# A change to a kernel

A Trainium2 kernel in Tile for eight cores. Each change is traced through the code before it is run; then its result is given, and at the end why.

## The inputs

From the reference program:

~~~python
kernel_name = 'mk_seq_preln_d1_jaxref_r4_b1bb38'
~~~

The reference program's inputs, by name, type and shape, before any split over the cores:

~~~text
L0_attn_q_x: bfloat16 [4, 2048, 256]
L0_attn_ln1_w: bfloat16 [256]
L0_attn_ln1_b: bfloat16 [256]
L0_attn_wq: bfloat16 [256, 256]
L0_attn_bq: bfloat16 [256]
L0_attn_wk: bfloat16 [256, 256]
L0_attn_bk: bfloat16 [256]
L0_attn_wv: bfloat16 [256, 256]
L0_attn_bv: bfloat16 [256]
L0_attn_wo: bfloat16 [256, 256]
L0_attn_bo: bfloat16 [256]
L0_attn_ln2_w: bfloat16 [256]
L0_attn_ln2_b: bfloat16 [256]
L0_attn_fc_w: bfloat16 [256, 1024]
L0_attn_fc_b: bfloat16 [1024]
L0_attn_proj_w: bfloat16 [1024, 256]
L0_attn_proj_b: bfloat16 [256]
L0_ffn_gate_w: bfloat16 [8, 256]
L0_ffn_gate_b: bfloat16 [8]
L0_ffn_expert_w: bfloat16 [8, 256, 256]
L0_ffn_expert_b: bfloat16 [8, 256]
~~~

## The kernel

This version passes the check below.

~~~python
import numpy as np
import concourse.bass as bass
from concourse import mybir
from concourse.libnrt import PhysicalAddress, get_dma_mask_from_physical, logical_to_physical_core_id
BF = mybir.dt.bfloat16
F32 = mybir.dt.float32
U32 = mybir.dt.uint32
ALU = mybir.AluOpType
ACTF = mybir.ActivationFunctionType
AX = mybir.AxisListType
PE = mybir.EngineType.PE
NB = 4
NR = 8
TOK = 256
EPS = 1e-5
BIG = float(2.0 ** 120)
def input_shard_spec():
    return {"L0_attn_q_x": (None, ("core_a", "core_b", "hbm"), None)}
def _pattern():
    pat = np.zeros((128, 2, 8), np.float32)
    for p in range(128):
        b = p % 32 - 16
        if 0 <= b < 8:
            pat[p, 1, b] = 1.0
            pat[p, 0, :] = -BIG
            pat[p, 0, b] = 0.0
    return pat
def kernel(tc, ins, outs):
    nc = tc.nc
    g = {k.replace("L0_", ""): v for k, v in ins.items()}
    x_d = g["attn_q_x"]
    out_d = outs[0]
    V, S, P, T = nc.vector, nc.scalar, nc.gpsimd, nc.tensor
    ident_d = nc.inline_tensor(np.eye(128, dtype=np.float32), name="ident_c")
    pat_d = nc.inline_tensor(_pattern().reshape(128, 16), name="pat_c")
    fT_dram = [nc.dram_tensor(f"fT_s{b}", [4, 128, TOK], BF) for b in range(NB)]
    v_dram = [nc.dram_tensor(f"v_s{b}", [16, 8, 32, 17], BF) for b in range(NB)]
    a_dram = [nc.dram_tensor(f"a_s{b}", [16, 8, 32, 16], BF) for b in range(NB)]
    with (
        tc.sbuf_pool(name="const", bufs=1) as cp,
        tc.sbuf_pool(name="work", bufs=3) as wp,
        tc.sbuf_pool(name="keep", bufs=1) as kp,
        tc.psum_pool(name="ps", bufs=8) as pp,
    ):
        def psum(dt=F32):
            return pp.tile([128, 512 if dt == F32 else 1024], dt, name="ps", tag="ps")
        Y = nc.sync
        xs = [kp.tile([128, 2, 256], BF, name=f"x{b}") for b in range(NB)]
        def load_x(b):
            Y.dma_start(out=xs[b][:], in_=x_d[b, :, :].rearrange("(p t) d -> p t d", t=2))
        identf = cp.tile([128, 128], F32, name="identf")
        pat32 = cp.tile([128, 2, 8], F32, name="pat32")
        wq_s = cp.tile([128, 2, 3, 256], BF, name="wqkv_raw")
        def col(eng, name, k):
            t = cp.tile([128, k], BF, name=name + "_col")
            eng.dma_start(out=t[:], in_=g[name][:].rearrange("(k p) -> p k", p=128))
            return t
        wo = cp.tile([128, 2, 256], BF, name="wo")
        bo = cp.tile([128, 256], BF, name="bo")
        brow = cp.tile([1, 3, 256], BF, name="brow")
        pb_bc = cp.tile([128, 256], BF, name="pb_bc")
        def wload(eng, i, n):
            eng.dma_start(out=wq_s[:, :, i, :], in_=g["attn_" + n][:, :].rearrange("(k p) n -> p k n", p=128))
        load_x(0)
        ln1w = col(Y, "attn_ln1_w", 2)
        S.dma_start(out=identf[:], in_=ident_d[:, :])
        wload(S, 0, "wq")
        load_x(1)
        wload(S, 1, "wk")
        Y.dma_start(out=pat32[:], in_=pat_d[:, :].rearrange("p (a b) -> p a b", a=2))
        ln1b = col(S, "attn_ln1_b", 2)
        load_x(2)
        wload(S, 2, "wv")
        load_x(3)
        for i, n in enumerate(("bq", "bk", "bv")):
            Y.dma_start(out=brow[:, i, :], in_=g["attn_" + n][:].unsqueeze(0))
        fc_raw = cp.tile([128, 2, 1024], BF, name="fc_raw")
        pj = cp.tile([128, 8, 256], BF, name="pj")
        ew = cp.tile([128, 8, 2, 256], BF, name="ew_raw")
        gw = cp.tile([8, 256], BF, name="gw")
        gb = cp.tile([1, 8], BF, name="gb")
        eb = cp.tile([128, 8, 256], BF, name="eb")
        vecs = {}
        def mid_loads():
            Y.dma_start(out=wo[:], in_=g["attn_wo"][:, :].rearrange("(k p) n -> p k n", p=128))
            Y.dma_start(out=bo[0:1, :], in_=g["attn_bo"][:].unsqueeze(0))
            Y.dma_start(out=fc_raw[:], in_=g["attn_fc_w"][:, :].rearrange("(k p) n -> p k n", p=128))
        def late_loads():
            Y.dma_start(out=pj[:], in_=g["attn_proj_w"][:, :].rearrange("(k p) n -> p k n", p=128))
            Y.dma_start(out=ew[:], in_=g["ffn_expert_w"][:, :, :].rearrange("e (k p) d -> p e k d", p=128))
            Y.dma_start(out=pb_bc[:], in_=g["attn_proj_b"][:].partition_broadcast(128))
            vecs["ln2w"] = col(Y, "attn_ln2_w", 2)
            vecs["ln2b"] = col(Y, "attn_ln2_b", 2)
            vecs["fcb"] = col(Y, "attn_fc_b", 8)
            Y.dma_start(out=eb[0:1], in_=g["ffn_expert_b"][:, :].unsqueeze(0))
            Y.dma_start(out=gw[:], in_=g["ffn_gate_w"][:, :])
            Y.dma_start(out=gb[:], in_=g["ffn_gate_b"][:].unsqueeze(0))
        neg1 = cp.tile([128, 1], F32, name="neg1")
        V.memset(neg1[:], -1.0)
        warm = cp.tile([128, 1], F32, name="warm")
        S.activation(out=warm[:], in_=neg1[:], func=ACTF.Exp)
        zero = cp.tile([128, 256], BF, name="zero")
        V.memset(zero[:], 0.0)
        ps = psum()
        for _ in range(26):
            T.matmul(ps[:, 0:256], lhsT=zero[:, 0:128], rhs=zero[:], start=True, stop=True)
        expo = cp.tile([128, 4], F32, name="expo")
        V.memset(expo[:, 0:2], -0.5)
        V.memset(expo[:, 2:4], 0.5)
        ones_row = cp.tile([128, 256], BF, name="ones_row")
        V.memset(ones_row[:], 0.0)
        V.memset(ones_row[0:1, :], 1.0)
        ones32 = cp.tile([1, 128], F32, name="ones32")
        V.memset(ones32[:], 1.0)
        V.memset(bo[:], 0.0)
        brow2 = cp.tile([128, 3, 256], BF, name="brow2")
        V.memset(brow2[:], 0.0)
        pat = cp.tile([128, 2, 8], BF, name="pat")
        ident = cp.tile([128, 128], BF, name="ident")
        ln1w32 = cp.tile([128, 2], F32, name="ln1w32")
        QK = [kp.tile([128, 2, 16, 64], BF, name=f"QK{b}") for b in range(NB)]
        vs = [kp.tile([128, 16, 2, 17], BF, name=f"v{b}") for b in range(NB)]
        def fill_pattern(b, eng):
            for i in range(2):
                eng.tensor_copy(
                    out=QK[b][:, i, :, :].rearrange("p h (n a) -> p h n a", n=8),
                    in_=pat[:, i, :].unsqueeze(1).unsqueeze(3).to_broadcast([128, 16, 8, 8]),
                )
            eng.memset(vs[b][:, :, :, 16:17], 1.0)
        wqkv = cp.tile([128, 2, 3, 256], BF, name="wqkv")
        def scale_w(i):
            for k in range(2):
                if i < 1:
                    V.tensor_scalar(out=wqkv[:, k, i], in0=wq_s[:, k, i], scalar1=ln1w32[:, k : k + 1], scalar2=None, op0=ALU.mult)
                else:
                    S.activation(out=wqkv[:, k, i], in_=wq_s[:, k, i], func=ACTF.Copy, scale=ln1w32[:, k : k + 1])
        def brows():
            for i in range(3):
                ps = psum()
                T.matmul(ps[0:1, 0:256], lhsT=ln1b[:, 0:1], rhs=wq_s[:, 0, i, :], start=True, stop=False)
                T.matmul(ps[0:1, 0:256], lhsT=ln1b[:, 1:2], rhs=wq_s[:, 1, i, :], start=False, stop=True)
                V.scalar_tensor_tensor(
                    out=brow2[0:1, i, :], in0=ps[0:1, 0:256], scalar=1.0 if i < 2 else 0.0, in1=brow[:, i, :],
                    op0=ALU.add, op1=ALU.add)
        fcw = cp.tile([128, 2, 1024], BF, name="fcw")
        fcb2 = cp.tile([128, 8], F32, name="fcb2")
        ewT = cp.tile([128, 2, 8, 256], BF, name="ewT")
        gwT = cp.tile([128, 2, 8], F32, name="gwT")
        gb256 = cp.tile([1, 8], F32, name="gb256")
        ln2w32 = cp.tile([128, 2], F32, name="ln2w32")
        def setup_fc():
            V.tensor_copy(out=ln2w32[:], in_=vecs["ln2w"][:])
            for k in range(2):
                V.tensor_scalar(out=fcw[:, k], in0=fc_raw[:, k], scalar1=ln2w32[:, k : k + 1], scalar2=None, op0=ALU.mult)
            ps = psum()
            for m in range(8):
                for k in range(2):
                    T.matmul(ps[:, m : m + 1], lhsT=fc_raw[:, k, m * 128 : (m + 1) * 128], rhs=vecs["ln2b"][:, k : k + 1],
                             start=(k == 0), stop=(k == 1))
            yield
            V.tensor_tensor(out=fcb2[:], in0=ps[:, 0:8], in1=vecs["fcb"][:], op=ALU.add)
            ps = psum(BF)
            for k in range(2):
                T.transpose(ps[:, k * 8 : (k + 1) * 8], gw[:, k * 128 : (k + 1) * 128], ident[0:8, 0:8])
            yield
            V.tensor_copy(out=gwT[:].rearrange("p k e -> p (k e)"), in_=ps[:, 0:16])
            V.tensor_scalar(out=gb256[:], in0=gb[:], scalar1=float(TOK), scalar2=None, op0=ALU.mult)
        def setup_ew(e2):
            ps = psum(BF)
            pv = ps[:].rearrange("p (e k o) -> p e k o", e=2, k=2)
            for e in range(2):
                for ok in range(2):
                    for dk in range(2):
                        T.transpose(pv[:, e, dk, ok * 128 : (ok + 1) * 128],
                                    ew[:, e2 * 2 + e, ok, dk * 128 : (dk + 1) * 128], ident[:])
                yield
            S.copy(out=ewT[:, :, e2 * 2 : e2 * 2 + 2, :].rearrange("p k e o -> p e k o"), in_=pv)
        def stats(src, tag):
            st = wp.tile([128, 2, 6], F32, name="st", tag=tag + "st")
            mv = wp.tile([128, 2, 2], F32, name="mv", tag=tag + "mv", bufs=4)
            for t in range(2):
                V.bn_stats(out=st[:, t, :], in_=src[:, t, :])
            for t in range(2):
                V.bn_aggr(out=mv[:, t, :], in_=st[:, t, :])
            return mv
        def rstd(mv, tag, two=False):
            n = 2 if two else 1
            u = wp.tile([128, n, 2], F32, name="u", tag=tag + "u")
            r = wp.tile([128, n, 2], F32, name="r", tag=tag, bufs=4)
            if two:
                w = wp.tile([128, 2], F32, name="w", tag=tag + "w")
                V.tensor_scalar(out=u[:, 0, :], in0=mv[:, :, 1], scalar1=1.0 + EPS, scalar2=EPS * EPS, op0=ALU.mult, op1=ALU.add)
                V.tensor_scalar(out=w[:], in0=mv[:, :, 1], scalar1=EPS, scalar2=None, op0=ALU.add)
                V.reciprocal(out=w[:], in_=w[:])
                V.tensor_tensor(out=u[:, 1, :], in0=u[:, 0, :], in1=w[:], op=ALU.mult)
            else:
                V.tensor_scalar(out=u[:, 0, :], in0=mv[:, :, 1], scalar1=EPS, scalar2=None, op0=ALU.add)
            P.tensor_tensor(out=r[:], in0=u[:], in1=expo[:, 0 : 2 * n].rearrange("p (a b) -> p a b", b=2), op=ALU.pow)
            return r
        def apply_ln(src, mv, r, z):
            for t in range(2):
                V.tensor_scalar(out=z[:, t, :], in0=src[:, t, :], scalar1=mv[:, t, 0:1], scalar2=r[:, 0, t : t + 1],
                                op0=ALU.subtract, op1=ALU.mult)
        def transp(zz):
            ps = psum(BF)
            pv = ps[:, 0:512].rearrange("p (k c) -> p k c", k=2)
            for t in range(2):
                for k in range(2):
                    T.transpose(pv[:, k, t * 128 : (t + 1) * 128], zz(t, k), ident[:])
            return pv
        def flat(t):
            return t[:].rearrange("p t n -> p (t n)")
        def batch(b):
            mv, r12 = ln1[b]
            z = wp.tile([128, 2, 256], BF, name="z", tag="z", bufs=4)
            apply_ln(xs[b], mv, r12, z)
            yield
            ps = transp(lambda t, k: z[:, t, k * 128 : (k + 1) * 128])
            yield
            zT = wp.tile([128, 2, 256], BF, name="zT", tag="zT")
            S.copy(out=zT[:], in_=ps)
            yield
            fT = wp.tile([128, 4, 256], BF, name="fT", tag="fT")
            def qk_mm(i):
                ps = psum()
                for m in range(2):
                    o = ps[:, m * 256 : (m + 1) * 256]
                    for k in range(2):
                        T.matmul(o, lhsT=wqkv[:, k, i, m * 128 : (m + 1) * 128],
                                 rhs=zT[:, k, :].rearrange("p (n j g) -> p j n g", n=8, j=4), start=(k == 0), stop=False)
                    T.matmul(o, lhsT=brow2[:, i, m * 128 : (m + 1) * 128], rhs=ones_row[:, 0:256], start=False, stop=True)
                return ps
            def qk_exp(ps):
                e = wp.tile([128, 512], BF, name="e", tag="e")
                S.activation(out=e[:], in_=ps[:], func=ACTF.Exp, bias=neg1[:])
                return e
            def qk_elu(i, e, ps):
                V.scalar_tensor_tensor(out=fT[:, 2 * i : 2 * i + 2, :].rearrange("p m c -> p (m c)"), in0=e[:], scalar=1.0,
                                       in1=ps[:], op0=ALU.min, op1=ALU.max)
            q_ps = qk_mm(0)
            yield
            e0 = qk_exp(q_ps)
            k_ps = qk_mm(1)
            yield
            qk_elu(0, e0, q_ps)
            e1 = qk_exp(k_ps)
            v_ps = psum()
            for t in range(2):
                o = v_ps[:, t * 256 : (t + 1) * 256]
                for k in range(2):
                    T.matmul(o, lhsT=zT[:, k, t * 128 : (t + 1) * 128], rhs=wqkv[:, k, 2, :], start=(k == 0), stop=False)
                T.matmul(o, lhsT=ones_row[:, 0:128], rhs=brow2[:, 2, :], start=False, stop=True)
            yield
            qk_elu(1, e1, k_ps)
            S.copy(out=vs[b][:, :, :, 0:16].rearrange("p h t e -> p t h e"),
                   in_=v_ps[:].rearrange("p (t h e) -> p t h e", t=2, h=16))
            yield
            Y.dma_start(out=fT_dram[b][:, :, :].rearrange("i p c -> p i c"), in_=fT[:])
            Y.dma_start(out=v_dram[b][:].rearrange("h (t n) s e -> (n s) (h t) e", t=2),
                        in_=vs[b][:].rearrange("p h t e -> p (h t) e"))
            for _ in range(DMA_W):
                yield
            for j in range(4):
                Y.dma_start(
                    out=QK[b][32 * j : 32 * j + 16].rearrange("d i h c -> d (i h) c"),
                    in_=fT_dram[b][:, :, j * 64 : (j + 1) * 64].rearrange("i (h d) c -> d (i h) c", d=16))
            Vg = wp.tile([128, 32, 17], BF, name="Vg", tag="Vg")
            Y.dma_start(out=Vg[:], in_=v_dram[b][:].rearrange("h n s e -> (h n) s e"))
            yield
            xr = kp.tile([128, 2, 256], BF, name=f"xr{b}")
            P.tensor_tensor(out=xr[:], in0=xs[b][:], in1=pb_bc[:].unsqueeze(1).to_broadcast([128, 2, 256]), op=ALU.add)
            for _ in range(DMA_W):
                yield
            A = wp.tile([128, 32, 16], BF, name="A", tag="A")
            sps, sms, ops = {}, {}, {}
            def stage1(js, i):
                for j in js:
                    sps[j * 2 + i] = psum()
                for gg in range(4):
                    c0 = i * 4 + gg
                    for j in js:
                        T.matmul(sps[j * 2 + i][:, gg * 128 : (gg + 1) * 128],
                                 lhsT=QK[b][32 * j : 32 * j + 24, 1].rearrange("p h (n a) -> p (h n) a", a=8)[:, :, c0],
                                 rhs=QK[b][32 * j : 32 * j + 24, 0].rearrange("p h (n a) -> p (h n) a", a=8)[:, :, c0], start=True, stop=True,
                                 tile_position=(32 * j, 0))
            def mask(js, i):
                for j in js:
                    u = j * 2 + i
                    sm = sms[u] = wp.tile([128, 512], BF, name="sm", tag="sm", bufs=8)
                    if u in (2, 3, 6):
                        V.tensor_scalar(out=sm[:], in0=sps[u][:], scalar1=0.0, scalar2=None, op0=ALU.max)
                    else:
                        S.activation(out=sm[:], in_=sps[u][:], func=ACTF.Relu)
            def stage2(js, i):
                for j in js:
                    u = j * 2 + i
                    if u // 4 not in ops:
                        ops[u // 4] = psum()
                    for gg in range(4):
                        gi = u * 4 + gg
                        T.matmul(ops[u // 4][:, (gi % 16) * 17 : (gi % 16) * 17 + 17],
                                 lhsT=sms[u][:, gg * 128 : (gg + 1) * 128], rhs=Vg[:, gi, :], start=True, stop=True)
            def norm(hf):
                ov = ops[hf][:, 0 : 16 * 17].rearrange("p (g e) -> p g e", e=17)
                dn = wp.tile([128, 16, 1], F32, name="dn", tag="dn")
                V.tensor_scalar(out=dn[:], in0=ov[:, :, 16:17], scalar1=1e-6, scalar2=None, op0=ALU.add)
                V.reciprocal(out=dn[:], in_=dn[:])
                V.tensor_tensor(out=A[:, hf * 16 : (hf + 1) * 16, :], in0=ov[:, :, 0:16],
                                in1=dn[:].to_broadcast([128, 16, 16]), op=ALU.mult)
            parts = [((0, 1), 0), ((0, 1), 1), ((2, 3), 0), ((2, 3), 1)]
            for i in range(7):
                if i < 4:
                    stage1(*parts[i])
                if 1 <= i < 5:
                    mask(*parts[i - 1])
                if 2 <= i < 6:
                    stage2(*parts[i - 2])
                if i == 4:
                    norm(0)
                if i == 6:
                    norm(1)
                yield
            Y.dma_start(out=a_dram[b][:].rearrange("h n s e -> (h n) s e"), in_=A[:])
            for _ in range(DMA_W):
                yield
            at = wp.tile([128, 2, 256], BF, name="at", tag="at")
            for t in range(2):
                Y.dma_start(out=at[:, t, :].rearrange("p (h e) -> p h e", h=16),
                            in_=a_dram[b][:, 4 * t : 4 * t + 4].rearrange("h n s e -> (n s) h e"))
            for _ in range(DMA_W):
                yield
            ps = transp(lambda t, k: at[:, t, k * 128 : (k + 1) * 128])
            yield
            tT = wp.tile([128, 2, 256], BF, name="tT", tag="tT")
            S.copy(out=tT[:], in_=ps)
            yield
            ps = psum()
            for t in range(2):
                o = ps[:, t * 256 : (t + 1) * 256]
                for k in range(2):
                    T.matmul(o, lhsT=tT[:, k, t * 128 : (t + 1) * 128], rhs=wo[:, k, :], start=(k == 0), stop=False)
                T.matmul(o, lhsT=ones_row[:, 0:128], rhs=bo[:], start=False, stop=True)
            yield
            xp = wp.tile([128, 2, 256], BF, name="xp", tag="xp")
            for t in range(2):
                V.scalar_tensor_tensor(out=xp[:, t, :], in0=z[:, t, :], scalar=r12[:, 1, t : t + 1],
                                       in1=ps[:, t * 256 : (t + 1) * 256], op0=ALU.mult, op1=ALU.add)
            mv = stats(xp, "b")
            r = rstd(mv, "r3")
            xs_ = wp.tile([128, 2, 256], BF, name="xs_", tag="xs_")
            P.tensor_tensor(out=xs_[:], in0=xp[:], in1=xr[:], op=ALU.add)
            yield
            yield
            hz = wp.tile([128, 2, 256], BF, name="hz", tag="hz")
            apply_ln(xp, mv, r, hz)
            yield
            ps = transp(lambda t, k: hz[:, t, k * 128 : (k + 1) * 128])
            yield
            hT = wp.tile([128, 2, 256], BF, name="hT", tag="hT")
            S.copy(out=hT[:], in_=ps)
            yield
            gl = wp.tile([128, 8, 256], BF, name="gl", tag="gl")
            fps = {}
            for m2 in range(5):
                if m2 < 4:
                    ps = fps[m2] = psum()
                    for mm in range(2):
                        m = m2 * 2 + mm
                        for k in range(2):
                            T.matmul(ps[:, mm * 256 : (mm + 1) * 256], lhsT=fcw[:, k, m * 128 : (m + 1) * 128], rhs=hT[:, k, :],
                                     start=(k == 0), stop=(k == 1))
                if m2 >= 1:
                    for mm in range(2):
                        m = m2 * 2 - 2 + mm
                        S.activation(out=gl[:, m, :], in_=fps[m2 - 1][:, mm * 256 : (mm + 1) * 256], func=ACTF.Gelu,
                                     bias=fcb2[:, m : m + 1])
                yield
            ps = psum()
            for t in range(2):
                for m in range(8):
                    T.matmul(ps[:, t * 256 : (t + 1) * 256], lhsT=gl[:, m, t * 128 : (t + 1) * 128], rhs=pj[:, m, :],
                             start=(m == 0), stop=(m == 7))
                yield
            x1 = kp.tile([128, 2, 256], BF, name=f"x1_{b}")
            V.tensor_tensor(out=flat(x1), in0=ps[:], in1=flat(xs_), op=ALU.add)
            mv = stats(x1, "c")
            r = rstd(mv, "r4")
            yield
            yield
            y = wp.tile([128, 2, 256], BF, name="y", tag="y")
            apply_ln(x1, mv, r, y)
            yield
            ps = transp(lambda t, k: y[:, t, k * 128 : (k + 1) * 128])
            yield
            ys = wp.tile([128, 2], F32, name="ys", tag="ys")
            yT = wp.tile([128, 2, 256], BF, name="yT", tag="yT", bufs=4)
            for k in range(2):
                S.activation(out=yT[:, k, :], in_=ps[:, k, :], func=ACTF.Copy, accum_out=ys[:, k : k + 1])
            yield
            ps = psum()
            for k in range(2):
                T.matmul(ps[0:1, 0:8], lhsT=ys[:, k : k + 1], rhs=gwT[:, k, :], start=(k == 0), stop=(k == 1))
            yield
            mine = wp.tile([1, 8], F32, name="mine", tag="mine")
            V.tensor_tensor(out=mine[:], in0=ps[0:1, 0:8], in1=gb256[:], op=ALU.add)
            send_gate(b, mine)
            for _ in range(GATE_W):
                yield
            ps = psum()
            T.matmul(ps[:, 0:64], lhsT=ones32[:], rhs=every[b][:].rearrange("p r e -> p (r e)"), start=True, stop=True)
            yield
            L = wp.tile([128, 8], F32, name="L", tag="L")
            V.tensor_reduce(out=L[:], in_=ps[:, 0:64].rearrange("p (r e) -> p e r", r=8), axis=AX.X, op=ALU.add)
            m8 = wp.tile([128, 8], F32, name="m8", tag="m8")
            V.max(out=m8[:], in_=L[:])
            ix = wp.tile([128, 8], U32, name="ix", tag="ix")
            V.max_index(out=ix[:], in_max=m8[:], in_values=L[:])
            d = wp.tile([128, 1], F32, name="d", tag="d")
            V.tensor_tensor(out=d[:], in0=m8[:, 0:1], in1=m8[:, 1:2], op=ALU.subtract)
            yield
            er = [nc.values_load(ix[0:1, r : r + 1], engines=[PE], min_val=0, max_val=7) for r in range(2)]
            th = wp.tile([128, 1], F32, name="th", tag="th")
            S.activation(out=th[:], in_=d[:], func=ACTF.Tanh, scale=0.5 / 2048.0)
            yield
            gt = wp.tile([128, 2], F32, name="gt", tag="gt")
            V.tensor_scalar(out=gt[:, 0:1], in0=th[:], scalar1=0.5, scalar2=0.5, op0=ALU.mult, op1=ALU.add)
            V.tensor_scalar(out=gt[:, 1:2], in0=th[:], scalar1=-0.5, scalar2=0.5, op0=ALU.mult, op1=ALU.add)
            gps = {}
            acc = x1
            for r in range(3):
                if r < 2:
                    ps = gps[r] = psum()
                    for t in range(2):
                        o = ps[:, t * 256 : (t + 1) * 256]
                        for k in range(2):
                            T.matmul(o, lhsT=yT[:, k, t * 128 : (t + 1) * 128],
                                     rhs=ewT[:, k, bass.ds(er[r], 1), :].rearrange("p e o -> p (e o)"),
                                     start=(k == 0), stop=False)
                        T.matmul(o, lhsT=ones_row[:, 0:128], rhs=eb[:, bass.ds(er[r], 1), :].rearrange("p e o -> p (e o)"),
                                 start=False, stop=True)
                if r >= 1:
                    G = wp.tile([128, 2, 256], BF, name="G", tag="G")
                    S.activation(out=flat(G), in_=gps[r - 1][:], func=ACTF.Gelu)
                    nx = wp.tile([128, 2, 256], BF, name="nx", tag=f"nx{r}")
                    V.scalar_tensor_tensor(out=flat(nx), in0=flat(G), scalar=gt[:, r - 1 : r], in1=flat(acc),
                                           op0=ALU.mult, op1=ALU.add)
                    acc = nx
                yield
            send_out(b, acc)
        def setup():
            yield from setup_fc()
            for e2 in range(4):
                yield from setup_ew(e2)
        DMA_W, GATE_W = 3, 6
        LAG = 7
        ln1 = {}
        def ln1_stats(b):
            mv = stats(xs[b], "a")
            ln1[b] = mv, rstd(mv, "r12", True)
        every = [kp.tile([1, 8, 8], F32, name=f"ev{b}") for b in range(NB)]
        recv = [kp.tile([128, 8, 512], BF, name=f"rc{b}") for b in range(NB)]
        ET = mybir.EngineType
        with (
            tc.collective(replica_groups=[list(range(8))], shared_outs=[e[:] for e in every] + [e[:] for e in recv], sems=8) as cc,
            tc.manual_schedule(engines={ET.PE, ET.Activation, ET.DVE, ET.Pool, ET.SP}),
        ):
            def send_gate(b, mine):
                n = cc.remote_dma_broadcast_einops(every[b][:], mine[:], remote_sem=cc.sems[b], repeat="R p e -> S p R e")
                cc.wait_inc(cc.sems[b], n, acquire=[every[b][:]])
            def phys_of(lg, node):
                return logical_to_physical_core_id(lg, node, trn_type="TRN2")
            def send_out(b, acc):
                cs = cc.sems[4 + b]
                for arm in tc.SwitchCoreId([ET.Pool, ET.SP], n=512):
                    rank = arm.logical % 8
                    phys = [phys_of(arm.logical - rank + r, arm.node_id_4) for r in range(8)]
                    if rank == 0:
                        Y.dma_start(out=out_d[b, 0:TOK, :].rearrange("(p t) d -> p (t d)", p=128), in_=flat(acc))
                        n = sum(bin(get_dma_mask_from_physical(phys[r], phys[0])).count("1") for r in range(1, 8))
                        cc.wait_inc(cs, n, acquire=[recv[b][:]])
                        Y.dma_start(out=out_d[b, TOK:, :].rearrange("(r p t) d -> p r (t d)", r=7, p=128), in_=recv[b][:, 1:8])
                    else:
                        to = PhysicalAddress.from_phys(phys[0])
                        cc.remote_dma(recv[b][:, rank, :], flat(acc), remote_sem=cs, pid=to.pnc, routing_id=to.rid,
                                      dma_engine_mask=get_dma_mask_from_physical(phys[rank], phys[0]))
            V.tensor_copy(out=ident[:], in_=identf[:])
            ln1_stats(0)
            V.tensor_copy(out=ln1w32[:], in_=ln1w[:])
            V.tensor_copy(out=pat[:], in_=pat32[:])
            scale_w(0)
            scale_w(1)
            scale_w(2)
            ln1_stats(1)
            P.memset(eb[:], 0.0)
            mid_loads()
            late_loads()
            fill_pattern(0, P)
            starts = [0, 7, 14, 21]
            work = [(starts[b], batch(b)) for b in range(NB)] + [(22, setup())]
            extra = {0: [brows, lambda: ln1_stats(2)], 2: [lambda: ln1_stats(3), lambda: fill_pattern(1, V)],
                     4: [lambda: fill_pattern(2, P)], 8: [lambda: fill_pattern(3, P)]}
            slot = 0
            while work:
                for start, gen in list(work):
                    if slot >= start and next(gen, 0) == 0:
                        work.remove((start, gen))
                for f in extra.get(slot, ()):
                    f()
                slot += 1
~~~

## The check

Each version is built for the chip and then run in the instruction-level simulator with its race detector on. The run must end, and the outputs must be finite and agree with the reference within bounds. A version can fail by a data race, a semaphore race, a deadlock, NaN or inf, wrong values, a read of memory that it has not written, or a refusal by the build. The simulator fills memory that was never written with NaN and refuses most reads of bytes that still belong to an earlier tile. Tile gives a tile its slot at its first write; tiles of one tag take their slots in the order in which the code first writes them, while other ready work may be reordered; a deadlock over slots is found when the kernel is built. The race detector takes semaphore waits and drains, with what follows from them, as order. Queue order serves between TensorE's matmuls and transposes, except in the row-tile case below; on another engine it does not order a compute instruction's write after an earlier compute instruction's read, whatever the distance. It also counts as data races, when nothing orders them, two engines on one PSUM bank and 32-partition quadrant, reads included; two matmuls from different row tiles of one tiling mode into one bank and quadrant; and two Pool instructions in which different Q7 cores both read or both write the same 16 partitions, the cores being counted from each operand's start partition. A wait on an engine's compute instruction covers its earlier compute instructions. Most reads of SBUF or PSUM bytes last written under another tensor's name are refused, padding included.

## Change 1, to the kernel above

~~~diff
--- before.py
+++ after.py
@@ -149,6 +149,7 @@
         gb256 = cp.tile([1, 8], F32, name="gb256")
         ln2w32 = cp.tile([128, 2], F32, name="ln2w32")
         def setup_fc():
+            yield dict(DVE=0.85, PE=0.5, ps=1)
             V.tensor_copy(out=ln2w32[:], in_=vecs["ln2w"][:])
             for k in range(2):
                 V.tensor_scalar(out=fcw[:, k], in0=fc_raw[:, k], scalar1=ln2w32[:, k : k + 1], scalar2=None, op0=ALU.mult)
@@ -157,36 +158,76 @@
                 for k in range(2):
                     T.matmul(ps[:, m : m + 1], lhsT=fc_raw[:, k, m * 128 : (m + 1) * 128], rhs=vecs["ln2b"][:, k : k + 1],
                              start=(k == 0), stop=(k == 1))
-            yield
+            yield dict(DVE=0.1, PE=0.1, ps=1, free=1)
             V.tensor_tensor(out=fcb2[:], in0=ps[:, 0:8], in1=vecs["fcb"][:], op=ALU.add)
             ps = psum(BF)
             for k in range(2):
                 T.transpose(ps[:, k * 8 : (k + 1) * 8], gw[:, k * 128 : (k + 1) * 128], ident[0:8, 0:8])
-            yield
+            yield dict(DVE=0.2, free=1)
             V.tensor_copy(out=gwT[:].rearrange("p k e -> p (k e)"), in_=ps[:, 0:16])
             V.tensor_scalar(out=gb256[:], in0=gb[:], scalar1=float(TOK), scalar2=None, op0=ALU.mult)
         def setup_ew(e2):
+            yield dict(PE=0.25, ps=1)
             ps = psum(BF)
             pv = ps[:].rearrange("p (e k o) -> p e k o", e=2, k=2)
             for e in range(2):
+                if e:
+                    yield dict(PE=0.25)
                 for ok in range(2):
                     for dk in range(2):
                         T.transpose(pv[:, e, dk, ok * 128 : (ok + 1) * 128],
                                     ew[:, e2 * 2 + e, ok, dk * 128 : (dk + 1) * 128], ident[:])
-                yield
+            yield dict(ACT=0.9, free=1)
             S.copy(out=ewT[:, :, e2 * 2 : e2 * 2 + 2, :].rearrange("p k e o -> p e k o"), in_=pv)
-        def stats(src, tag):
+        def interleave(gens):
+            free = dict.fromkeys(("PE", "ACT", "DVE", "POOL", "SP", "DMA"), 0.0)
+            banks = [0.0] * 8
+            jobs = [[t, h, g, next(g), 0] for t, h, g in gens]
+            while jobs:
+                best = None
+                for job in jobs:
+                    ready, h, _, c, _ = job
+                    start = ready
+                    for e in ("PE", "ACT", "DVE", "POOL", "SP"):
+                        if c.get(e, 0):
+                            start = max(start, free[e])
+                    n = c.get("ps", 0)
+                    if n > len(banks):
+                        continue
+                    if n:
+                        start = max(start, sorted(banks)[n - 1])
+                    if best is None or start + h < best[0] - 1e-9:
+                        best = (start + h, start, job)
+                _, start, job = best
+                ready, h, gen, c, held = job
+                n = c.get("ps", 0)
+                banks.sort()
+                banks[:] = banks[n:]
+                end = start
+                for e in ("PE", "ACT", "DVE", "POOL", "SP"):
+                    if c.get(e, 0):
+                        free[e] = max(free[e], start) + c[e] + 0.03
+                        end = max(end, free[e])
+                    if c.get(e + "a", 0):
+                        free[e] = max(free[e], start) + c[e + "a"]
+                if c.get("dma", 0):
+                    free["DMA"] = max(free["DMA"], start + 1.0) + c["dma"]
+                    end = max(end, free["DMA"] + 1.0)
+                end += c.get("lat", 0.17)
+                banks.extend([end] * c.get("free", 0))
+                job[0] = end
+                job[3] = next(gen, None)
+                if job[3] is None:
+                    jobs.remove(job)
+        def stats(src, tag, _=True, two=False):
+            n = 2 if two else 1
             st = wp.tile([128, 2, 6], F32, name="st", tag=tag + "st")
             mv = wp.tile([128, 2, 2], F32, name="mv", tag=tag + "mv", bufs=4)
+            u = wp.tile([128, n, 2], F32, name="u", tag=tag + "u", bufs=4)
             for t in range(2):
                 V.bn_stats(out=st[:, t, :], in_=src[:, t, :])
             for t in range(2):
                 V.bn_aggr(out=mv[:, t, :], in_=st[:, t, :])
-            return mv
-        def rstd(mv, tag, two=False):
-            n = 2 if two else 1
-            u = wp.tile([128, n, 2], F32, name="u", tag=tag + "u")
-            r = wp.tile([128, n, 2], F32, name="r", tag=tag, bufs=4)
             if two:
                 w = wp.tile([128, 2], F32, name="w", tag=tag + "w")
                 V.tensor_scalar(out=u[:, 0, :], in0=mv[:, :, 1], scalar1=1.0 + EPS, scalar2=EPS * EPS, op0=ALU.mult, op1=ALU.add)
@@ -195,6 +236,10 @@
                 V.tensor_tensor(out=u[:, 1, :], in0=u[:, 0, :], in1=w[:], op=ALU.mult)
             else:
                 V.tensor_scalar(out=u[:, 0, :], in0=mv[:, :, 1], scalar1=EPS, scalar2=None, op0=ALU.add)
+            return mv, u
+        def rpow(u, tag):
+            n = u.shape[1]
+            r = wp.tile([128, n, 2], F32, name="r", tag=tag, bufs=4)
             P.tensor_tensor(out=r[:], in0=u[:], in1=expo[:, 0 : 2 * n].rearrange("p (a b) -> p a b", b=2), op=ALU.pow)
             return r
         def apply_ln(src, mv, r, z):
@@ -212,14 +257,14 @@
             return t[:].rearrange("p t n -> p (t n)")
         def batch(b):
             mv, r12 = ln1[b]
+            yield dict(DVE=0.52)
             z = wp.tile([128, 2, 256], BF, name="z", tag="z", bufs=4)
             apply_ln(xs[b], mv, r12, z)
-            yield
+            yield dict(PE=0.25, ps=1)
             ps = transp(lambda t, k: z[:, t, k * 128 : (k + 1) * 128])
-            yield
+            yield dict(ACT=0.48, free=1)
             zT = wp.tile([128, 2, 256], BF, name="zT", tag="zT")
             S.copy(out=zT[:], in_=ps)
-            yield
             fT = wp.tile([128, 4, 256], BF, name="fT", tag="fT")
             def qk_mm(i):
                 ps = psum()
@@ -237,11 +282,12 @@
             def qk_elu(i, e, ps):
                 V.scalar_tensor_tensor(out=fT[:, 2 * i : 2 * i + 2, :].rearrange("p m c -> p (m c)"), in0=e[:], scalar=1.0,
                                        in1=ps[:], op0=ALU.min, op1=ALU.max)
+            yield dict(PE=0.7, ps=1)
             q_ps = qk_mm(0)
-            yield
+            yield dict(ACT=0.57, PE=0.7, ps=1)
             e0 = qk_exp(q_ps)
             k_ps = qk_mm(1)
-            yield
+            yield dict(DVE=0.6, ACT=0.57, PE=0.7, ps=1, free=1)
             qk_elu(0, e0, q_ps)
             e1 = qk_exp(k_ps)
             v_ps = psum()
@@ -250,27 +296,23 @@
                 for k in range(2):
                     T.matmul(o, lhsT=zT[:, k, t * 128 : (t + 1) * 128], rhs=wqkv[:, k, 2, :], start=(k == 0), stop=False)
                 T.matmul(o, lhsT=ones_row[:, 0:128], rhs=brow2[:, 2, :], start=False, stop=True)
-            yield
+            yield dict(DVE=0.6, ACT=0.48, free=2)
             qk_elu(1, e1, k_ps)
             S.copy(out=vs[b][:, :, :, 0:16].rearrange("p h t e -> p t h e"),
                    in_=v_ps[:].rearrange("p (t h e) -> p t h e", t=2, h=16))
-            yield
+            yield dict(SP=0.8, dma=2.6)
             Y.dma_start(out=fT_dram[b][:, :, :].rearrange("i p c -> p i c"), in_=fT[:])
             Y.dma_start(out=v_dram[b][:].rearrange("h (t n) s e -> (n s) (h t) e", t=2),
                         in_=vs[b][:].rearrange("p h t e -> p (h t) e"))
-            for _ in range(DMA_W):
-                yield
+            yield dict(SP=1.9, dma=1.9, POOLa=1.1)
             for j in range(4):
                 Y.dma_start(
                     out=QK[b][32 * j : 32 * j + 16].rearrange("d i h c -> d (i h) c"),
                     in_=fT_dram[b][:, :, j * 64 : (j + 1) * 64].rearrange("i (h d) c -> d (i h) c", d=16))
             Vg = wp.tile([128, 32, 17], BF, name="Vg", tag="Vg")
             Y.dma_start(out=Vg[:], in_=v_dram[b][:].rearrange("h n s e -> (h n) s e"))
-            yield
             xr = kp.tile([128, 2, 256], BF, name=f"xr{b}")
             P.tensor_tensor(out=xr[:], in0=xs[b][:], in1=pb_bc[:].unsqueeze(1).to_broadcast([128, 2, 256]), op=ALU.add)
-            for _ in range(DMA_W):
-                yield
             A = wp.tile([128, 32, 16], BF, name="A", tag="A")
             sps, sms, ops = {}, {}, {}
             def stage1(js, i):
@@ -287,7 +329,7 @@
                 for j in js:
                     u = j * 2 + i
                     sm = sms[u] = wp.tile([128, 512], BF, name="sm", tag="sm", bufs=8)
-                    if u in (2, 3, 6):
+                    if j % 2 == 0:
                         V.tensor_scalar(out=sm[:], in0=sps[u][:], scalar1=0.0, scalar2=None, op0=ALU.max)
                     else:
                         S.activation(out=sm[:], in_=sps[u][:], func=ACTF.Relu)
@@ -309,6 +351,21 @@
                                 in1=dn[:].to_broadcast([128, 16, 16]), op=ALU.mult)
             parts = [((0, 1), 0), ((0, 1), 1), ((2, 3), 0), ((2, 3), 1)]
             for i in range(7):
+                c = dict(PE=0.0, ACT=0.0, DVE=0.0, ps=0, free=0)
+                if i < 4:
+                    c["PE"] += 0.35
+                    c["ps"] += 2
+                if 1 <= i < 5:
+                    c["ACT"] += 0.48
+                    c["DVE"] += 0.6
+                    c["free"] += 2
+                if 2 <= i < 6:
+                    c["PE"] += 0.5
+                    c["ps"] += i % 2 == 0
+                if i in (4, 6):
+                    c["DVE"] += 0.85
+                    c["free"] += 1
+                yield c
                 if i < 4:
                     stage1(*parts[i])
                 if 1 <= i < 5:
@@ -319,49 +376,54 @@
                     norm(0)
                 if i == 6:
                     norm(1)
-                yield
+            yield dict(SP=0.4, dma=0.4)
             Y.dma_start(out=a_dram[b][:].rearrange("h n s e -> (h n) s e"), in_=A[:])
-            for _ in range(DMA_W):
-                yield
+            yield dict(SP=0.8, dma=1.8)
             at = wp.tile([128, 2, 256], BF, name="at", tag="at")
             for t in range(2):
                 Y.dma_start(out=at[:, t, :].rearrange("p (h e) -> p h e", h=16),
                             in_=a_dram[b][:, 4 * t : 4 * t + 4].rearrange("h n s e -> (n s) h e"))
-            for _ in range(DMA_W):
-                yield
+            yield dict(PE=0.25, ps=1)
             ps = transp(lambda t, k: at[:, t, k * 128 : (k + 1) * 128])
-            yield
+            yield dict(ACT=0.48, free=1)
             tT = wp.tile([128, 2, 256], BF, name="tT", tag="tT")
             S.copy(out=tT[:], in_=ps)
-            yield
+            yield dict(PE=0.7, ps=1)
             ps = psum()
             for t in range(2):
                 o = ps[:, t * 256 : (t + 1) * 256]
                 for k in range(2):
                     T.matmul(o, lhsT=tT[:, k, t * 128 : (t + 1) * 128], rhs=wo[:, k, :], start=(k == 0), stop=False)
                 T.matmul(o, lhsT=ones_row[:, 0:128], rhs=bo[:], start=False, stop=True)
-            yield
+            yield dict(DVE=2.0, free=1)
             xp = wp.tile([128, 2, 256], BF, name="xp", tag="xp")
             for t in range(2):
                 V.scalar_tensor_tensor(out=xp[:, t, :], in0=z[:, t, :], scalar=r12[:, 1, t : t + 1],
                                        in1=ps[:, t * 256 : (t + 1) * 256], op0=ALU.mult, op1=ALU.add)
-            mv = stats(xp, "b")
-            r = rstd(mv, "r3")
+            mv, u = stats(xp, "b", True)
+            yield dict(POOL=0.7, POOLa=1.1)
+            r = rpow(u, "r3")
             xs_ = wp.tile([128, 2, 256], BF, name="xs_", tag="xs_")
             P.tensor_tensor(out=xs_[:], in0=xp[:], in1=xr[:], op=ALU.add)
-            yield
-            yield
+            yield dict(DVE=0.52)
             hz = wp.tile([128, 2, 256], BF, name="hz", tag="hz")
             apply_ln(xp, mv, r, hz)
-            yield
+            yield dict(PE=0.25, ps=1)
             ps = transp(lambda t, k: hz[:, t, k * 128 : (k + 1) * 128])
-            yield
+            yield dict(ACT=0.48, free=1)
             hT = wp.tile([128, 2, 256], BF, name="hT", tag="hT")
             S.copy(out=hT[:], in_=ps)
-            yield
-            gl = wp.tile([128, 8, 256], BF, name="gl", tag="gl")
+            gl = wp.tile([128, 8, 256], BF, name="gl", tag="gl", bufs=2)
             fps = {}
             for m2 in range(5):
+                c = dict(PE=0.0, ACT=0.0, ps=0, free=0)
+                if m2 < 4:
+                    c["PE"] = 0.45
+                    c["ps"] = 1
+                if m2 >= 1:
+                    c["ACT"] = 0.72
+                    c["free"] = 1
+                yield c
                 if m2 < 4:
                     ps = fps[m2] = psum()
                     for mm in range(2):
@@ -374,41 +436,42 @@
                         m = m2 * 2 - 2 + mm
                         S.activation(out=gl[:, m, :], in_=fps[m2 - 1][:, mm * 256 : (mm + 1) * 256], func=ACTF.Gelu,
                                      bias=fcb2[:, m : m + 1])
-                yield
-            ps = psum()
-            for t in range(2):
+            for t in range(2):
+                yield dict(PE=0.9, ps=1 - t)
+                if t == 0:
+                    ps = psum()
                 for m in range(8):
                     T.matmul(ps[:, t * 256 : (t + 1) * 256], lhsT=gl[:, m, t * 128 : (t + 1) * 128], rhs=pj[:, m, :],
                              start=(m == 0), stop=(m == 7))
-                yield
+            yield dict(DVE=1.75, free=1)
             x1 = kp.tile([128, 2, 256], BF, name=f"x1_{b}")
             V.tensor_tensor(out=flat(x1), in0=ps[:], in1=flat(xs_), op=ALU.add)
-            mv = stats(x1, "c")
-            r = rstd(mv, "r4")
-            yield
-            yield
+            mv, u = stats(x1, "c", True)
+            yield dict(POOL=0.7)
+            r = rpow(u, "r4")
+            yield dict(DVE=0.52)
             y = wp.tile([128, 2, 256], BF, name="y", tag="y")
             apply_ln(x1, mv, r, y)
-            yield
+            yield dict(PE=0.25, ps=1)
             ps = transp(lambda t, k: y[:, t, k * 128 : (k + 1) * 128])
-            yield
+            yield dict(ACT=0.72, free=1)
             ys = wp.tile([128, 2], F32, name="ys", tag="ys")
             yT = wp.tile([128, 2, 256], BF, name="yT", tag="yT", bufs=4)
             for k in range(2):
                 S.activation(out=yT[:, k, :], in_=ps[:, k, :], func=ACTF.Copy, accum_out=ys[:, k : k + 1])
-            yield
+            yield dict(PE=0.1, ps=1)
             ps = psum()
             for k in range(2):
                 T.matmul(ps[0:1, 0:8], lhsT=ys[:, k : k + 1], rhs=gwT[:, k, :], start=(k == 0), stop=(k == 1))
-            yield
+            yield dict(DVE=0.08, free=1)
             mine = wp.tile([1, 8], F32, name="mine", tag="mine")
             V.tensor_tensor(out=mine[:], in0=ps[0:1, 0:8], in1=gb256[:], op=ALU.add)
+            yield dict(POOL=0.3, lat=4.2)
             send_gate(b, mine)
-            for _ in range(GATE_W):
-                yield
+            yield dict(PE=0.1, ps=1)
             ps = psum()
             T.matmul(ps[:, 0:64], lhsT=ones32[:], rhs=every[b][:].rearrange("p r e -> p (r e)"), start=True, stop=True)
-            yield
+            yield dict(DVE=0.7, free=1, lat=0.6)
             L = wp.tile([128, 8], F32, name="L", tag="L")
             V.tensor_reduce(out=L[:], in_=ps[:, 0:64].rearrange("p (r e) -> p e r", r=8), axis=AX.X, op=ALU.add)
             m8 = wp.tile([128, 8], F32, name="m8", tag="m8")
@@ -417,17 +480,29 @@
             V.max_index(out=ix[:], in_max=m8[:], in_values=L[:])
             d = wp.tile([128, 1], F32, name="d", tag="d")
             V.tensor_tensor(out=d[:], in0=m8[:, 0:1], in1=m8[:, 1:2], op=ALU.subtract)
-            yield
-            er = [nc.values_load(ix[0:1, r : r + 1], engines=[PE], min_val=0, max_val=7) for r in range(2)]
-            th = wp.tile([128, 1], F32, name="th", tag="th")
-            S.activation(out=th[:], in_=d[:], func=ACTF.Tanh, scale=0.5 / 2048.0)
-            yield
-            gt = wp.tile([128, 2], F32, name="gt", tag="gt")
-            V.tensor_scalar(out=gt[:, 0:1], in0=th[:], scalar1=0.5, scalar2=0.5, op0=ALU.mult, op1=ALU.add)
-            V.tensor_scalar(out=gt[:, 1:2], in0=th[:], scalar1=-0.5, scalar2=0.5, op0=ALU.mult, op1=ALU.add)
             gps = {}
             acc = x1
-            for r in range(3):
+            for r in range(4):
+                c = dict(PE=0.0, ACT=0.0, DVE=0.0, ps=0, free=0)
+                if r < 2:
+                    c["PE"] = 0.7 if r else 1.4
+                    c["ps"] = 1
+                if r == 0:
+                    c["ACT"] = 0.1
+                if 1 <= r < 3:
+                    c["ACT"] = 0.48
+                    c["free"] = 1
+                if r >= 2:
+                    c["DVE"] = 0.7
+                yield c
+                if r == 0:
+                    er = [nc.values_load(ix[0:1, i : i + 1], engines=[PE], min_val=0, max_val=7) for i in range(2)]
+                    th = wp.tile([128, 1], F32, name="th", tag="th")
+                    S.activation(out=th[:], in_=d[:], func=ACTF.Tanh, scale=0.5 / 2048.0)
+                if r == 1:
+                    gt = wp.tile([128, 2], F32, name="gt", tag="gt")
+                    V.tensor_scalar(out=gt[:, 0:1], in0=th[:], scalar1=0.5, scalar2=0.5, op0=ALU.mult, op1=ALU.add)
+                    V.tensor_scalar(out=gt[:, 1:2], in0=th[:], scalar1=-0.5, scalar2=0.5, op0=ALU.mult, op1=ALU.add)
                 if r < 2:
                     ps = gps[r] = psum()
                     for t in range(2):
@@ -438,25 +513,23 @@
                                      start=(k == 0), stop=False)
                         T.matmul(o, lhsT=ones_row[:, 0:128], rhs=eb[:, bass.ds(er[r], 1), :].rearrange("p e o -> p (e o)"),
                                  start=False, stop=True)
-                if r >= 1:
+                if r >= 2:
+                    nx = wp.tile([128, 2, 256], BF, name="nx", tag=f"nx{r}")
+                    V.scalar_tensor_tensor(out=flat(nx), in0=flat(G), scalar=gt[:, r - 2 : r - 1], in1=flat(acc),
+                                           op0=ALU.mult, op1=ALU.add)
+                    acc = nx
+                if 1 <= r < 3:
                     G = wp.tile([128, 2, 256], BF, name="G", tag="G")
                     S.activation(out=flat(G), in_=gps[r - 1][:], func=ACTF.Gelu)
-                    nx = wp.tile([128, 2, 256], BF, name="nx", tag=f"nx{r}")
-                    V.scalar_tensor_tensor(out=flat(nx), in0=flat(G), scalar=gt[:, r - 1 : r], in1=flat(acc),
-                                           op0=ALU.mult, op1=ALU.add)
-                    acc = nx
-                yield
+            yield dict(POOL=0.5, SP=1.0, dma=3.0)
             send_out(b, acc)
         def setup():
-            yield from setup_fc()
-            for e2 in range(4):
-                yield from setup_ew(e2)
-        DMA_W, GATE_W = 3, 6
-        LAG = 7
+            for f in (setup_fc(), *(setup_ew(e2) for e2 in range(4))):
+                yield from f
         ln1 = {}
         def ln1_stats(b):
-            mv = stats(xs[b], "a")
-            ln1[b] = mv, rstd(mv, "r12", True)
+            mv, u = stats(xs[b], "a", True, True)
+            ln1[b] = mv, rpow(u, "r12")
         every = [kp.tile([1, 8, 8], F32, name=f"ev{b}") for b in range(NB)]
         recv = [kp.tile([128, 8, 512], BF, name=f"rc{b}") for b in range(NB)]
         ET = mybir.EngineType
@@ -495,15 +568,10 @@
             mid_loads()
             late_loads()
             fill_pattern(0, P)
-            starts = [0, 7, 14, 21]
-            work = [(starts[b], batch(b)) for b in range(NB)] + [(22, setup())]
-            extra = {0: [brows, lambda: ln1_stats(2)], 2: [lambda: ln1_stats(3), lambda: fill_pattern(1, V)],
-                     4: [lambda: fill_pattern(2, P)], 8: [lambda: fill_pattern(3, P)]}
-            slot = 0
-            while work:
-                for start, gen in list(work):
-                    if slot >= start and next(gen, 0) == 0:
-                        work.remove((start, gen))
-                for f in extra.get(slot, ()):
-                    f()
-                slot += 1
+            brows()
+            ln1_stats(2)
+            fill_pattern(1, V)
+            ln1_stats(3)
+            fill_pattern(2, P)
+            fill_pattern(3, P)
+            interleave([(0.0, 0.0, batch(b)) for b in range(NB)] + [(20.0, 0.6, setup())])
~~~

### Trace

1. The diff in order.
 - `setup_fc`, `setup_ew`: yields now carry cost dicts, with one yield before the first work; they write `fcw`, `fcb2`, `gwT`, `gb256`, `ewT`.
 - `interleave`: new emitter. It picks the job with the least start + h and tracks engine times and 8 PSUM banks.
 - `stats`/`rpow`: `u` moves into `stats` (bufs 4); the pow becomes its own step.
 - `batch`: waits by slot become costs; `mask` splits by `j % 2`; `gl` gets bufs=2; the expert loop has four trips, with tags nx2 and nx3.
 - Tail: `starts`/`extra` are removed; four batches start at 0.0 and setup at (20.0, 0.6).

2. The expert loop. Trip 0 loads `er` and `th` and fills gps[0]. Trip 1 writes `gt`, fills gps[1] and makes G from gps[0]. Trip 2 first uses that G with `gt[:, 0:1]`, then makes G from gps[1]. Trip 3 uses it with `gt[:, 1:2]`. G, gt and acc are each written before they are read.

3. `rpow`: `n = u.shape[1]` gives 2 for ln1 and 1 otherwise, and `expo[:, 0 : 2 * n]` matches. The operands are F32 in SBUF, so Pool is not asked to touch PSUM. `mask` on VectorE reads one PSUM input and writes SBUF, so it is legal.

4. Can `best` stay None through lack of banks? A batch holds 2, 2, 3, 3, 1, 1, 0 after stage trips 0 to 6 (trip 2 takes 3 and frees 2; trip 4 takes 1 and frees 3). The answer depends on the emission order, so the loop is run by hand. Batches are A, B, C, D; each engine adds 0.03 and each end adds 0.17.

5. Front part. A's first DVE step is at 0, then B 0.55, C 1.10, D 1.65. A's q is at 2.10, its k at 3.56, its v at 5.02; B's at 2.83, 4.29, 5.75. A's `qk_elu(1)` is at 6.38 and its fT store at 7.18 (`end` = 8.18 + 2.6 + 1 + 0.17 = 11.95). C's q is at 6.48, its v at 8.63; D's v is at 11.16. The fourth `fT` (D, bufs 3) is thus written after A's fT store is already issued, and the fourth `zT` comes after A's v matmuls. No slot cycle arises here.

6. Gathers: A 11.95, B 14.71, C 17.15, D 21.65; ends 19.05, 23.55, 25.45, 27.35. D's `Vg` (fourth of bufs 3) is queued on SP between A's trips 3 and 4, so it waits for A's trip 5 stage2. The PE work up to there is A's trips 4 and 5 plus B's first trips, whose loads sit earlier on SP. That closes the cycle question.

7. Does setup get emitted before its results are read? In the old loop, setup started at slot 22, and a batch reached its FFN later than that. Now nothing but `start + h` decides. Setup's first cost is `dict(DVE=0.85, PE=0.5, ps=1)`, so its start is the later of both engines' free times, plus 0.6. Any step with a smaller start goes first.

8. Stage trips from 19.05. A trips: 19.05, 19.60, 20.40, 21.45, 22.50, 24.48, 25.64. Setup's key against what was taken: 20.83 against A's 20.40; 21.88 against A's 21.45; 22.93 against 22.50. A's norm takes DVE to 23.98, so the key is 24.58, while B goes at 23.55 and 24.10 and A at 24.48. Key 25.33 loses to B's 25.01; 26.49 to A's 25.64 and C's 25.89; 27.12 to B's 26.52; 28.00 to C's 27.40; 28.63 to D's 27.78 and B's trip 4 at 28.16.

9. Bank peak there: B 3, C 2, D 2, so one is left, and B's trip 4 needs one and frees three. C's trip 2 at 30.34 takes the last three and frees two. The bank list never blocks every job, so `best` is not None and step 4's question closes.

10. Continuing: DVE is at 29.64 after B's trip 4. Key 30.24 loses to B's trip 5 at 29.81; 30.94 to C's trip 2 at 30.34; 31.82 to B's trip 6 at 30.97; 32.45 to C's trip 3 at 31.85; 33.33 to C's trip 4 at 32.90. DVE is then 34.38, key 34.98. A's transpose of `at` is at 33.43, its copy at 33.88, and C's trip 5 at 34.55. Key 35.68 loses to A's `wo` matmuls at 35.08; 36.41 to C's norm at 35.25; 36.73 to A's xp at 36.13, which holds DVE until 38.16.

11. Key 38.76 loses to D's trip 1 at 38.16; 39.39 to A's pow at 38.33 and D's trip 2 at 38.96; 40.44 to A's `hz` at 39.59; 40.74 to D's trip 3 at 40.14; 41.62 to A's transpose at 41.02; 41.90 to B's `wo` at 41.30; 42.63 to A's hT copy at 41.47 and D's trip 4 at 42.03. That trip holds DVE until 43.51, so the key becomes 44.11.

12. A's FFN trip m2 = 0 costs only PE and ps. It is ready at 42.15 and starts at 42.56, below 44.11. So `T.matmul(..., lhsT=fcw[:, k, m * 128 : (m + 1) * 128], ...)` is emitted while `setup_fc` has not passed its first yield. The only write of `fcw` is `V.tensor_scalar(out=fcw[:, k], ...)` after that yield. Nothing in `interleave` expresses the dependence, since each job has only its own ready time.

13. Could rounding rescue it? The losses of setup in steps 8 to 11 are by about 0.3 or more, and the last, 44.11 against 42.56, by 1.55. The emission is plain Python arithmetic, so it is the same on every run.

14. Consequence: dependencies come from accesses as traced. A read ahead of the first write has no producer to wait for, and the later write becomes a write after a read. `fcw` has neither data nor a slot at that read. `fcb2` is exposed in the next trip's Gelu bias, unless setup gets in between.

15. Remaining places: `gl` with bufs=2 needs the earlier batch's `pj` matmuls; its full order is not run out here, and step 12 comes earlier. `yT`, `z` and r12 have 4 slots for 4 batches.

16. Weighing: the certain fault is the read of `fcw` before anything has written it, fixed by the emission order. It precedes any value comparison, and NaN would be only its consequence. The forecast is a read of unwritten memory.

Verdict before the run: it reads memory that it has not written, or goes out of bounds (chance of passing: 12 in 100).

### Result

The version read memory that it had not written, or went out of bounds.

~~~text
concourse.bass_interp.WorkerFailure: Worker process crashed during simulation: 1 (exit code 1), 2 (exit code 1), 3 (exit code 1), 4 (exit code 1), 5 (exit code 1), 6 (exit code 1), 7 (exit code 1), 8 (exit code 1)
Worker 1 raised RuntimeError: Attempt to read data for sbuf tensor fcw_195 (id: 44) accessed memory that's uninitialized
(The other workers' errors are in this exception's `raised`, and on stderr.)
~~~

## Trying a fix

Step 12 found this fault. The message's `fcw_195` is the `fcw` tile, read by batch A's first FFN matmuls at 42.56 while `setup()`, entered as `(20.0, 0.6, setup())`, still had key 44.11. The same ordering gap exposes `fcb2`, `gwT`, `gb256` and `ewT`.

~~~diff
--- before.py
+++ after.py
@@ -575,3 +575,4 @@
             fill_pattern(2, P)
             fill_pattern(3, P)
-            interleave([(0.0, 0.0, batch(b)) for b in range(NB)] + [(20.0, 0.6, setup())])
+            interleave([(0.0, 0.0, setup())])
+            interleave([(0.0, 0.0, batch(b)) for b in range(NB)])
~~~

All five setup results are now traced before any batch reads them, so each read has a producer. Setup needs only loads and `ident`, all traced before it, and by its cost dicts holds at most two PSUM banks at a time. Batch order stays as traced up to 42.56. The later order shifts; the risk is `gl` with two slots, but batch C's first Gelu comes at about 51 against A's last `pj` matmuls near 48. A second hidden fault remains possible. Chance of passing: 86 in 100.

The patched version passed the check.

The run confirms that `fcw` is written before its reads and that no other checked fault shows; it was not run on a chip. The patch cures the fault but adds more order than needed: all of setup, `ewT` included, precedes every batch, so its interleaving is given up. The try's "42.56" and "key 44.11" recount to 40.96 and 42.63, so its "as traced up to 42.56" is false too. So is its "about 51": batch C's gather of `at` ends at 45.22, so its first Gelu cannot start before 52.8 even with every engine free, which leaves the try's point on `gl` standing.

## Why change 1 failed

Dependencies are tracked over accesses in emission order, so a read traced ahead of its first write has no producer to wait for. `interleave` emits the job with the least `start + h` and knows no data dependence between jobs.

In the passing kernel the fixed slots protected these lines: `(22, setup())` wrote `fcw` at slot 22, and batch 0's FFN came at slot 35.

A chip would be harmed: TensorE would take as weights whatever SBUF held, and nothing makes it wait for VectorE (not run).

The trace in hindsight. Step 12 decided it, and its order is right, but its 44.11 against 42.56 does not recount: the code gives 42.63 against 40.96, so the last margin in step 13 is 1.67. The times go wrong in step 8.

Step 8: "Key 25.33 loses to B's 25.01": A's trip 5 had moved PE to 25.01, so the key was 25.61. At A's 24.48 the key was 25.33, and at C's 25.89 it was 27.12. C's trip 1 cannot start at "27.40": it needs two banks, and the second comes free only at 27.57. B's trip 4 is ready at 27.57 too and stands earlier in the job list, so it goes then, against a key of 28.00; D's trip 0 follows at 28.10 and C's trip 1 at 29.75.

Step 9: the peak of B 3, C 2, D 2 does not occur, since B's trip 4 is emitted, and gives back three banks, before D takes two; C's trip 2 starts at 31.26. Its conclusion, that the banks never block every job, holds as far as batch 0's FFN.

Steps 10 and 11 carry the false order on, so their times are false too. D's trips 1 to 4 come only after batch 0's first FFN step, which starts at 40.96 while B's xp step holds DVE until 42.03.

Setup lost each of these choices anyway. The first result settles the `fcw` order. In the failing version the doubt on `fcb2` stays not run, while that on `gl`, over slots, was settled when the kernel was built; the patched version passed with setup emitted first and `gl` still at bufs=2, so neither fails there.

To carry over. When a fixed emission order is replaced by a cost-driven one, check for each buffer that one generator writes and another reads that something forces the write to be emitted first: the picker itself, or, as in the patch, emission before the picker starts on the readers. A start time and a bias do not force it, since busy engines can push the writer back.
